# A change to a kernel

A Trainium2 kernel in raw Bass. Each change is traced through the code before it is run; then its result is given, and at the end why.

## The inputs

From the reference program:

~~~python
kernel_name = 'mk_gnn_ffn_d1_gnn_r8_1f9429'
~~~

The reference program's inputs, by name, type and shape:

~~~text
x: float32 [2500, 256]
src: int32 [42500]
dst: int32 [42500]
L0_gnn_Wq: float32 [256, 256]
L0_gnn_bq: float32 [256]
L0_gnn_Wk: float32 [256, 256]
L0_gnn_bk: float32 [256]
L0_gnn_Wv: float32 [256, 256]
L0_gnn_bv: float32 [256]
L0_gnn_Wskip: float32 [256, 256]
L0_gnn_bskip: float32 [256]
L0_gnn_gamma: float32 [256]
L0_gnn_beta_ln: float32 [256]
L0_ffn_W_gat: float32 [256, 16]
L0_ffn_att_src: float32 [4, 4]
L0_ffn_att_dst: float32 [4, 4]
L0_ffn_b_gat: float32 [16]
L0_ffn_ln_gamma: float32 [16]
L0_ffn_ln_beta: float32 [16]
L0_ffn_W1: float32 [4, 256, 512]
L0_ffn_b1: float32 [4, 512]
L0_ffn_W2: float32 [4, 512, 256]
L0_ffn_b2: float32 [4, 256]
L0_ffn_edge_index: int32 [2, 131072]
~~~

## The kernel

This version passes the check below. Parts that the changes do not touch are left out, as marked.

~~~python
from contextlib import ExitStack
import concourse.bass as bass
from concourse import mybir
from concourse.alu_op_type import AluOpType as ALU
F32 = mybir.dt.float32
BF16 = mybir.dt.bfloat16
I32 = mybir.dt.int32
U32 = mybir.dt.uint32
ACT = mybir.ActivationFunctionType
AX_X = mybir.AxisListType.X
ds = bass.ds
N = 2500
# ... lines 13 to 15 left out
T = 125
NT = N // T
SEG = 500
NSEG = N // SEG
# ... lines 20 to 23 left out
FC = F // 128
LN_EPS = 1e-5
# ... lines 26 to 47 stand in the diff
    ctx = ExitStack()
    with ctx:
        def sb(name, shape, dt=F32):
# ... lines 51 to 76 stand in the diff
        qT = QK[:, 0:KC * N].rearrange("p (k n) -> p k n", k=KC)
        kT = QK[:, KC * N:2 * KC * N].rearrange("p (k n) -> p k n", k=KC)
        S_all = QK[:, 0:H * N].rearrange("p (h n) -> p h n", h=H)
# ... lines 80 to 91 left out
        counts = sb("counts", [128, N])
        mask = sb("mask", [128, N], BF16)
        lnc = sb("lnc", [128, N])
        L = [sb(f"L{i}", [128, N]) for i in range(2)]
# ... lines 96 to 102 left out
        hid = sb("hid", [128, 2, FC, 128])
# ... lines 104 to 119 left out
        S = ctx.enter_context(nc.psum_tensor("S", [128, NSEG, 512], F32))
# ... lines 121 to 124 left out
        ints = [L[0][:, 0:1024].bitcast(I32), L[1][:, 0:1024].bitcast(I32)]
        rowkey = [counts[:, 0:1024], lnc[:, 0:1024]]
# ... lines 127 to 159 stand in the diff
        xn_ready = sem("xn_ready")
        xn_turned = sem("xn_turned")
        xt_ready = sem("xt_ready")
        proj_done = sem("proj_done")
        proj_kept = sem("proj_kept")
# ... lines 165 to 171 stand in the diff
            return {n: sem(f"{n}_{g}") for n in names}
        a = attention_sems("a")
# ... lines 174 to 194 left out
        passed = sem("passed")
        def wait_apart(eng, s, value):
# ... lines 197 to 206 stand in the diff
            sp.dma_start(X[0:T], x.rearrange("(t p) d -> p t d", p=T)).then_inc(x_loaded, 16)
            def weights(dst, src_ap, slow=False):
                sp.dma_start(dst, src_ap, allow_slow_non_contiguous=slow).then_inc(w_loaded, 16)
            def spread(row, p):
                return row.rearrange("(a n) -> a n", a=1).broadcast_to([p, row.shape[0]])
            weights(wqk[:, 0], Wq.rearrange("(k p) n -> p k n", p=128))
            weights(wqk[:, 1], Wk.rearrange("(k p) n -> p k n", p=128))
            weights(wvs[:, :, 0:D], Wv.rearrange("(k p) n -> p k n", p=128))
            weights(wvs[:, :, D:2 * D], Wskip.rearrange("(k p) n -> p k n", p=128))
# ... lines 216 to 218 left out
            weights(bqk[:, 1], bk.rearrange("(k p) -> p k", p=128), True)
            weights(wg_sb[:], Wgat.rearrange("(k p) n -> p k n", p=128))
            weights(rows_ln[:, 0], spread(gamma, 128))
            weights(rows_ln[:, 1], spread(beta, 128))
            weights(att[:, 0], spread(att_src.rearrange("h e -> (h e)"), 128))
            weights(att[:, 1], spread(att_dst.rearrange("h e -> (h e)"), 128))
            weights(gat_rows[:, 0], spread(b_gat, 128))
            weights(gat_rows[:, 1], spread(g_gamma, 128))
            weights(gat_rows[:, 2], spread(g_beta, 128))
# ... lines 228 to 287 stand in the diff
            sp.wait_ge(a["qk_done"], H * NT)
            sp.dma_start(S_all[0:T], s_rows.rearrange("h t p -> h (t p)").rearrange("(a h) n -> a h n", a=1)
                         .broadcast_to([T, H, N])).then_inc(s_loaded, 16)
            sp.wait_ge(a["av_done"], NSEG * H * NT)
            sp.wait_ge(a["y_ready"], NT)
# ... lines 293 to 301 stand in the diff
            sp.wait_ge(stored, 16 * NT)
        @block.gpsimd
        def _(pool):
            pool.memset(zeros, 0.0).then_inc(zeros_ready, 1)
            pool.iota(dummyrow[:, 0:512], pattern=[[1, 512]], base=DUMMY, channel_multiplier=0,
                      allow_small_or_imprecise_dtypes=True).then_inc(const_ready, 1)
            pool.iota(dummyrow[:, 512:1024], pattern=[[1, 512]], base=DUMMY, channel_multiplier=0,
                      allow_small_or_imprecise_dtypes=True).then_inc(const_ready, 1)
# ... lines 310 to 318 stand in the diff
            pool.memset(ones_row[:], 1.0).then_inc(const_ready, 1)
            pool.memset(qz[:], 0.0).then_inc(qz_zeroed, 1)
            pool.wait_ge(const_ready, 10)
            pool.affine_select(out=ident[:], in_=ident[:], compare_op=ALU.not_equal, fill=1.0, base=0,
                               pattern=[[-1, 128]], channel_multiplier=1).then_inc(const_ready, 1)
# ... lines 324 to 355 stand in the diff
            def turn(s):
                if not (first and s < 2):
                    pe.wait_ge(sems["kept"], n + s - 1)
                for j in range(TPS):
                    last = pe.transpose(TP[(vpar * NSEG + s) % 2][0:T, j * T:(j + 1) * T],
                                        tiles[vpar % len(tiles)][0:T, (TPS * s + j) * T:(TPS * s + j + 1) * T],
                                        ident[0:T, 0:T])
                last.then_inc(sems["turned"], 1)
            def sums(s):
                pe.wait_ge(sems["kept"], n + s + 1)
                if s == 0 and o_free is not None:
                    pe.wait_ge(sems["o_kept"], o_free)
# ... lines 368 to 372 left out
                last.then_inc(sems["av_done"], 1)
# ... lines 374 to 379 left out
        def keep_turned(act, sems, v, vpar, first, segs=range(NSEG)):
            for s in segs:
                n = NSEG * v + s
                act.wait_ge(sems["turned"], n + 1)
                if not (first and s < 4):
                    act.wait_ge(sems["av_done"], n - 3)
                act.activation(PT[0:T, (vpar * NSEG + s) % 4, :], TP[(vpar * NSEG + s) % 2][0:T, 0:SEG],
                               ACT.Copy).then_inc(sems["kept"], 1)
        def exps(act, sems, tiles, u, h):
            act.wait_ge(sems["nm_ready"], u + 1)
            act.activation(tiles[h % len(tiles)][0:T, :], tiles[h % len(tiles)][0:T, :], ACT.Exp, bias=nm[0:T, h:h + 1],
                           accum_out=den[0:T, h:h + 1]).then_inc(sems["exp_done"], 1)
        @block.tensor
# ... lines 393 to 401 stand in the diff
                last = pe.transpose(S[:, 1 + c // 4, (c % 4) * 128:(c % 4 + 1) * 128],
                                    rowkey[1][:, c * 128:(c + 1) * 128], ident[:])
            last.then_inc(keycols_done, 1)
            def project(t, first):
# ... lines 406 to 424 left out
                pe.matmul(S[0:T, 4, :], ones_row[:, 0:T], bvs[:, :], start=False, stop=True).then_inc(proj_done, 1)
# ... lines 426 to 429 left out
            def logits(t, h, wait_masked, lent):
                u = H * t + h
                pe.wait_ge(a["qz_ready"], u + 1)
                if wait_masked:
                    pe.wait_ge(a["masked"], u)
# ... lines 435 to 439 left out
                last.then_inc(a["qk_done"], 1)
# ... lines 441 to 457 left out
            def tile_a(t, first, second):
                for h in range(H):
                    lent = None
                    if h >= 2 and not first:
                        pe.wait_ge(a["masked"], H * t + h)
                    if h == 0 and not first and not second:
                        lent = (a["h_kept"], t - 1)
                    if h == 2 and not first:
                        epi1(t - 1)
                        lent = (a["y_ready"], t)
                    if h == 3 and not first:
                        epi2(t - 1)
                        lent = (a["xt2_ready"], t)
                    logits(t, h, not (first and h == 0), lent)
                    if not (first and h == 0):
                        v = H * t + h - 1
                        turn_and_sum(pe, a, L, v, h + 3, (h + 3) % 4, values_a, C, first and h == 1,
                                     None if first or (second and h == 0) else v - 3)
                if not first:
                    pe.wait_ge(a["masked"], H * t + H)
                    epi3(t - 1)
# ... lines 479 to 489 left out
            pe.transpose(S[0:H * NT, 0, 0:T], s_all[0:T].rearrange("p h t -> p (h t)"), ident[0:T, 0:T]).then_inc(s_turned, 1)
# ... lines 491 to 537 left out
            with pe.Fori(1, NT) as t:
                experts(t, False)
# ... lines 540 to 558 stand in the diff
                               bias=nmr[0:T, ds(t, 1)], scale=rs[0:T, ds(t, 1)]).then_inc(xn_ready, 1)
                act.wait_ge(xn_turned, t + 1)
                if not first:
                    act.wait_ge(proj_done, 2 * t)
                act.activation(xt[:], TP[0][:, 0:KC * T].rearrange("p (k n) -> p k n", k=KC), ACT.Copy).then_inc(xt_ready, 1)
                act.wait_ge(proj_done, 2 * t + 1)
                for w, dst_ap, sc in ((0, qT, 1.0), (1, kT, 1.0)):
                    for m in range(KC):
                        last = act.activation(dst_ap[:, m, ds(t * T, T)], S[:, 3, (w * KC + m) * T:(w * KC + m + 1) * T],
# ... lines 568 to 570 left out
                act.activation(VS[0:T].rearrange("p (w t d) -> p w t d", w=2, t=NT)[:, :, ds(t, 1), :]
                               .rearrange("p w t d -> p w (t d)"),
                               S[0:T, 4, :].rearrange("p (w d) -> p w d", w=2), ACT.Copy).then_inc(proj_kept, 1)
# ... lines 574 to 576 left out
            def copy_q(t, h, wait):
                r = (h % 2) * C
                if wait:
                    act.wait_ge(a["qk_done"], H * (t - 1) + h + 1)
                act.activation(qz[r:r + C, h, :], qT[r:r + C, h // 2, ds(t * T, T)], ACT.Copy, scale=QSCALE)\
                   .then_inc(a["qz_ready"], 1)
            def keep_sums(v, h, wait):
                act.wait_ge(a["av_done"], NSEG * (v + 1))
                if wait is not None:
                    act.wait_ge(a["epi1"], wait)
                act.activation(oT[0:C, h, :], O[0:C, h * T:(h + 1) * T], ACT.Copy).then_inc(a["o_kept"], 1)
            def logs(sems, t):
                act.wait_ge(sems["mask_ready"], t + 1)
                act.activation(counts[0:T], counts[0:T], ACT.Ln, bias=tiny[0:T]).then_inc(sems["ln_ready"], 1)
# ... lines 591 to 601 left out
            def tile_a(t, first, last):
                for h in range(H):
                    if h == 3 and not first:
                        turn_copy(t - 1)
                    if not (first and h == 0):
                        keep_turned(act, a, H * t + h - 1, h + 3, first and h == 1)
                    exps(act, a, L, H * t + h, h)
                    if not (first and h == 0):
                        second = isinstance(t, int) and t == 1 and h == 0
                        keep_sums(H * t + h - 1, (h + 3) % 4,
                                  None if first or second else (t if h else t - 1))
                    if not last:
                        copy_q(t + 1, h, True)
                    if h == 2 and not last:
                        logs(a, t + 1)
                    if h == 2 and not first:
                        gelu_of(t - 1)
# ... lines 619 to 633 left out
            act.activation(sT[0:H * NT, :], S[0:H * NT, 0, 0:T], ACT.Copy).then_inc(s_kept, 1)
# ... lines 635 to 664 left out
            def experts(t, first):
# ... lines 666 to 668 left out
                act.activation(xt[:], TP[0][:, 0:KC * T].rearrange("p (k n) -> p k n", k=KC), ACT.Copy).then_inc(e_xt, 1)
# ... lines 670 to 681 left out
        def _(v):
# ... lines 683 to 688 left out
            def make_keys(i, dst_i, src_i, P, width):
                key, tmp = rowkey[i][0:P, 0:width], rowtmp[i][0:P, 0:width]
                step(v.tensor_scalar(tmp, dst_i, float(N), None, ALU.min), keystep)
                step(v.tensor_scalar(key, src_i, float(N - 1), None, ALU.min), keystep)
                step(v.scalar_tensor_tensor(key, tmp, float(N), key, ALU.mult, ALU.add), keystep)
                spare = dummyrow[0:P, 0:width]
                outside = out_of_range[0:P, 0:width]
                step(v.tensor_scalar(outside, tmp, float(N), None, ALU.is_ge), keystep)
                step(v.tensor_tensor(tmp, spare, key, ALU.subtract), keystep)
                step(v.tensor_tensor(tmp, tmp, outside, ALU.mult), keystep)
# ... lines 699 to 732 stand in the diff
                if t < NT - 1:
                    step(v.bn_aggr(mv[0:T, t, :], stats[0:T]))
            v.bn_aggr(mv[0:T, NT - 1, :], stats[0:T]).then_inc(rs_ready, 1)
            v.wait_ge(dev_ready, 1)
# ... lines 737 to 758 stand in the diff
            def lnc_of(sems, t):
                v.wait_ge(sems["ln_ready"], t + 1)
                v.tensor_tensor(lnc[0:T], mask[0:T], counts[0:T], ALU.add).then_inc(sems["lnc_ready"], 1)
            def row_max(sems, u, t, tile_L, h, in0, warm, close_last):
                wait_apart(v, sems["lnc_ready"], t + 1)
                v.tensor_tensor_reduce(out=tile_L[0:T].rearrange("p (s n) -> p s n", s=NSEG), in0=in0,
                                       in1=lnc[0:T].rearrange("p (s n) -> p s n", s=NSEG), scale=1.0, scalar=NEG,
                                       op0=ALU.add, op1=ALU.max, accum_out=mx[0:T, h:h + 1]).then_inc(sems["masked"], 1)
                if close_last:
                    denominators(sems, t - 1)
                v.wait_ge(sems["masked"], u + 1)
                if warm:
                    v.wait_ge(sems["exp_done"], u - H + 1)
                v.tensor_scalar(nm[0:T, h:h + 1], mx[0:T, h:h + 1], NEG_FLOOR, -1.0, ALU.max, ALU.mult)\
                 .then_inc(sems["nm_ready"], 1)
            LINKS = 8
            def divide_a(t):
                v.wait_ge(a["epi1"], t + 1)
                skip = SK[0:T, ds(t, 1), :].rearrange("p a d -> p (a d)")
                for h in range(H):
                    last = v.scalar_tensor_tensor(y[0:T, h * C:(h + 1) * C], S[0:T, 0, h * C:(h + 1) * C],
                                                  rden[0:T, h:h + 1], skip[:, h * C:(h + 1) * C], ALU.mult, ALU.add)
                last.then_inc(a["y_ready"], 1)
            def finish_a(t):
                n = [0]
                def link(ins):
                    n[0] += 1
                    ins.then_inc(a["vs"], 1)
                    wait_apart(v, a["vs"], LINKS * t + n[0])
# ... lines 788 to 806 left out
            def keep_h(t):
# ... lines 808 to 810 left out
                for i in range(2):
                    last = v.tensor_tensor(prod[0:T, i], S[0:T, 0, 0:16], att[0:T, i], ALU.mult)
                last.then_inc(b["x2_ready"], 1)
                v.wait_ge(b["x2_ready"], t + 1)
                v.tensor_reduce(s_all[0:T, :, ds(t, 1)].rearrange("p h a -> p (h a)"),
                                prod[0:T, 0].rearrange("p (h e) -> p h e", h=H), AX_X, ALU.add)
                v.tensor_reduce(t_all[0:T, ds(t, 1), :].rearrange("p a h -> p (a h)"),
                                prod[0:T, 1].rearrange("p (h e) -> p h e", h=H), AX_X, ALU.add).then_inc(a["h_kept"], 1)
            def denominators(sems, t):
                v.wait_ge(sems["exp_done"], H * t + H)
                v.tensor_scalar(rden[0:T], den[0:T], 1e-16, None, ALU.add).then_inc(sems["summed"], 1)
# ... lines 822 to 828 stand in the diff
                    if h == 2 and not first:
                        divide_a(t - 1)
                    v.wait_ge(a["qk_done"], u + 1)
                    if not (first and h < 2):
                        v.wait_ge(a["turned"], NSEG * (u - 1))
                    row_max(a, u, t, L[h % 2], h, S[0:T, :, 0:SEG], not first, h == 0 and not first)
                    if h == 2 and not last:
                        mask_of(a, t + 1, False)
                    if h == 2 and not first:
                        finish_a(t - 1)
# ... lines 839 to 850 stand in the diff
            lnc_of(a, 0)
            tile_a(0, True, False)
            with v.Fori(1, NT - 1) as t:
                tile_a(t, False, False)
            tile_a(NT - 1, False, True)
            denominators(a, NT - 1)
            divide_a(NT - 1)
# ... lines 858 to 864 stand in the diff
            def read_sums(t):
                v.wait_ge(b["epi1"], t + 1)
                for h in range(H):
                    last = v.tensor_scalar(agg[0:T, ds(t, 1), h * NEXP:(h + 1) * NEXP].rearrange("p a e -> p (a e)"),
                                           S[0:T, 1, h * NEXP:(h + 1) * NEXP], rden[0:T, h:h + 1], None, ALU.mult)
                last.then_inc(b["agg_read"], 1)
            def tile_b(t, first, last):
                for h in range(H):
# ... lines 873 to 876 left out
                    v.tensor_scalar(e, S_all[0:T, h, :], t_all[0:T, ds(t, 1), h:h + 1].rearrange("p a b -> p (a b)"),
                                    None, ALU.add).then_inc(b["vs"], 1)
                    v.wait_ge(b["vs"], 2 * u + 1)
                    v.scalar_tensor_tensor(e, e, 0.2, e, ALU.mult, ALU.max).then_inc(b["vs"], 1)
                    v.wait_ge(b["vs"], 2 * u + 2)
# ... lines 882 to 885 left out
                    if h == 3 and not last:
                        v.wait_ge(b["masked"], u + 1)
# ... lines 888 to 915 left out
            v.tensor_scalar(nmr[0:T], var, 1.0 / 16, None, ALU.mult).then_inc(gvar, 1)
# ... lines 917 to 938 left out
            v.tensor_tensor(gate[0:T], score, over_cols(best, NEXP), ALU.subtract).then_inc(gmax, 1)
# ... lines 940 to 945 left out
            def norm_again(t):
                xrow = X[0:T, ds(t, 1), :].rearrange("p a d -> p (a d)")
                v.tensor_scalar(xn[0:T], xrow, mv[0:T, ds(t, 1), 0:1].rearrange("p a b -> p (a b)"),
                                rs[0:T, ds(t, 1)], ALU.subtract, ALU.mult).then_inc(e_xn, 1)
            def experts(t, first, last):
                xrow = X[0:T, ds(t, 1), :].rearrange("p a d -> p (a d)")
                for e in range(NEXP):
# ... lines 953 to 961 left out
                    v.tensor_tensor(z[0:T], S[0:T, 3 + e % 2, 0:D], b2_sb[0:T, e], ALU.add).then_inc(e_step, 1)
                    v.wait_ge(e_step, n + 1)
                    v.scalar_tensor_tensor(y[0:T], z[0:T], gate[0:T, ds(t, 1), e:e + 1].rearrange("p a b -> p (a b)"),
                                           xrow if e == 0 else y[0:T], ALU.mult, ALU.add).then_inc(e_step, 1)
# ... lines 966 to 988 left out
~~~

## The check

Each version is built for the chip and then run in the instruction-level simulator with its race detector on. The run must end, and the outputs must be finite and agree with the reference within bounds. A version can fail by a data race, a semaphore race, a deadlock, NaN or inf, wrong values, a read of memory that it has not written, or a refusal by the build. The simulator fills memory that was never written with NaN and refuses most reads of bytes that still belong to an earlier tile. The race detector takes semaphore waits and drains, with what follows from them, as order. Queue order serves between TensorE's matmuls and transposes, except in the row-tile case below; on another engine it does not order a compute instruction's write after an earlier compute instruction's read, whatever the distance. It also counts as data races, when nothing orders them, two engines on one PSUM bank and 32-partition quadrant, reads included; two matmuls from different row tiles of one tiling mode into one bank and quadrant; and two Pool instructions in which different Q7 cores both read or both write the same 16 partitions, the cores being counted from each operand's start partition. A wait on an engine's compute instruction covers its earlier compute instructions. Most reads of SBUF or PSUM bytes last written under another tensor's name are refused, padding included.

## Change 1, to the kernel above

~~~diff
--- before.py
+++ after.py
@@ -26,22 +26,19 @@
 NEG = -1e30
 NEG_FLOOR = -1e20
 QSCALE = C ** -0.5
-W = 4
+W = 2
 PA, PB = 125, 128
 EA, EB = 42500, 131072
 LA, LB = W * PA, W * PB
-GA, GB = EA // LA, EB // LB
+GPA, GPB = 10, 8
+CA, CB = W * GPA, W * GPB
+NBA, NBB = EA // (LA * GPA), EB // (LB * GPB)
 EARLIER = 4096.0
 DUMMY = N * N
 ROWS = N + 1
-BATCH = 5
-STEPS = GA // BATCH
-B_EARLY = (STEPS - 1) * BATCH
-B_TILE0 = BATCH
-B_TILE = (GB - B_EARLY - B_TILE0) // (NT - 1)
-assert GA % BATCH == 0 and B_EARLY + B_TILE0 + B_TILE * (NT - 1) == GB
-SLOTS = 2 * BATCH
-assert B_TILE < SLOTS
+RING_A, RING_B = 2, 3
+B_EARLY = NBB - RING_B * NT
+assert NBA % RING_A == 1 and RING_B <= B_EARLY <= RING_B + 1
 SEG_ORDER = [1, 2, 3, 4, 0]
 def build(nc, x, src_a, dst_a, Wq, bq, Wk, bk, Wv, bv, Wskip, bskip, gamma, beta, Wgat, att_src, att_dst,
           b_gat, g_gamma, g_beta, W1, b1, W2, b2, edge_index, out):
@@ -51,26 +48,28 @@
             return ctx.enter_context(nc.sbuf_tensor(name, shape, dt))
         def sem(name):
             return ctx.enter_context(nc.semaphore(name))
-        table_a = nc.dram_tensor("table_a", [ROWS * N, 1], F32).ap()
-        table_b = nc.dram_tensor("table_b", [ROWS * N, 1], F32).ap()
+        tables_a = [nc.dram_tensor(f"table_a{i}", [ROWS * N, 1], F32).ap() for i in range(2)]
+        tables_b = [nc.dram_tensor(f"table_b{i}", [ROWS * N, 1], F32).ap() for i in range(2)]
         keys_a = nc.dram_tensor("keys_a", [EA], F32).ap()
         keys_b = nc.dram_tensor("keys_b", [EB], F32).ap()
         s_rows = nc.dram_tensor("s_rows", [H, NT, T], F32).ap()
         ident = sb("ident", [128, 128])
         ones_row = sb("ones_row", [1, 128])
-        slot_a = sb("slot_a", [128, W])
-        slot_b = sb("slot_b", [128, W])
+        spare_a = sb("spare_a", [128, CA])
+        spare_b = sb("spare_b", [128, CB])
         order_a = sb("order_a", [128, W, LB], BF16)
         order_b = sb("order_b", [128, W, LB], BF16)
         eps = sb("eps", [128, 1])
         tiny = sb("tiny", [128, 1])
-        KA = sb("KA", [128, GA * W])
-        KB = sb("KB", [128, GB * W])
-        keyrow = sb("keyrow", [128, SLOTS, LB])
-        weight = sb("weight", [128, SLOTS, W])
-        cell = sb("cell", [128, SLOTS, W], U32)
-        shift = sb("shift", [128, W])
-        moved = sb("moved", [128, W])
+        KA = sb("KA", [128, NBA * CA])
+        KB = sb("KB", [128, NBB * CB])
+        keyrow_b = sb("keyrow_b", [128, RING_B, GPB * LB])
+        weight_a = sb("weight_a", [128, RING_A, CA])
+        weight_b = sb("weight_b", [128, RING_B, CB])
+        cell_a = sb("cell_a", [128, RING_A, CA], U32)
+        cell_b = sb("cell_b", [128, RING_B, CB], U32)
+        shift = sb("shift", [128, CA])
+        moved = sb("moved", [128, CA])
         X = sb("X", [128, NT, D])
         QK = sb("QK", [128, 2 * KC * N])
         VS = sb("VS", [128, 2 * NT * D])
@@ -127,33 +126,34 @@
         rowtmp = [counts[:, 1024:2048], lnc[:, 1024:2048]]
         dummyrow = mask[:, 0:2048].bitcast(F32)
         out_of_range = QK[:, 1024:2048]
-        equal = hid[:].rearrange("p a f n -> p (a f n)").bitcast(BF16).rearrange("p (c n) -> p c n", c=W)
-        spare_rows = keyrow[:].rearrange("p s n -> p (s n)")
+        equal = hid[:].rearrange("p a f n -> p (a f n)").bitcast(BF16).rearrange("p (c n) -> p c n", c=4)
+        keyrow_a = [counts, lnc]
+        spare_rows = keyrow_b[:].rearrange("p s n -> p (s n)")
         LB4 = [L[0], L[1], spare_rows[:, 0:N], spare_rows[:, N:2 * N]]
         zeros = PT[:, :, :].rearrange("p a b -> p (a b)")
+        QA = EA // 500
         const_ready = sem("const_ready")
         zeros_ready = sem("zeros_ready")
         ea_loaded = sem("ea_loaded")
         eb_loaded = sem("eb_loaded")
         x_loaded = sem("x_loaded")
         w_loaded = sem("w_loaded")
-        zero_a = sem("zero_a")
-        zero_b = sem("zero_b")
+        zero_a = [sem(f"zero_a{i}") for i in range(2)]
+        zero_b = [sem(f"zero_b{i}") for i in range(2)]
         keystep = sem("keystep")
         rowkeys_ready = sem("rowkeys_ready")
         keycols_done = sem("keycols_done")
         keycols_ready = sem("keycols_ready")
         keys_stored_a = sem("keys_stored_a")
         keys_stored_b = sem("keys_stored_b")
-        row_a = [sem(f"row_a{j}") for j in range(BATCH)]
-        row_b = [sem(f"row_b{j}") for j in range(BATCH)]
-        row_t = [sem(f"row_t{j}") for j in range(B_TILE)]
+        row_a = [sem(f"row_a{j}") for j in range(RING_A)]
+        row_b = [sem(f"row_b{j}") for j in range(RING_B)]
         step_a = sem("step_a")
         step_b = sem("step_b")
         cells_a = sem("cells_a")
         cells_b = sem("cells_b")
-        scattered_a = sem("scattered_a")
-        scattered_b = sem("scattered_b")
+        landed_a = [sem(f"landed_a{i}") for i in range(2)]
+        landed_b = [sem(f"landed_b{i}") for i in range(2)]
         vstep = sem("vstep")
         rs_ready = sem("rs_ready")
         dev_ready = sem("dev_ready")
@@ -165,7 +165,7 @@
         qz_zeroed = sem("qz_zeroed")
         block = ctx.enter_context(nc.Block())
         def attention_sems(g):
-            names = ["counts_loaded", "mask_ready", "ln_ready", "lnc_ready", "vs", "qk_done", "masked",
+            names = ["half_loaded", "counts_loaded", "mask_ready", "ln_ready", "lnc_ready", "vs", "qk_done", "masked",
                      "nm_ready", "exp_done", "turned", "kept", "av_done", "o_kept", "qz_ready",
                      "epi1", "y_ready", "gelu_done", "var_ready", "dev_done", "xn2_ready", "epi2", "xt2_ready",
                      "epi3", "h_kept", "agg_read", "summed", "x2_ready"]
@@ -197,10 +197,19 @@
             eng.wait_ge(s, value)
             if not isinstance(value, int):
                 eng.sem_inc(passed, 1)
+        def clear(eng, table, done):
+            eng.dma_start(table[0:N * N, :].rearrange("(p r n) o -> p r (n o)", p=T, n=2000),
+                          zeros[0:T, 0:2000].rearrange("p (o n) -> p o n", o=1)
+                          .broadcast_to([T, N * N // T // 2000, 2000])).then_inc(done, 16)
+            eng.dma_start(table[N * N:N * ROWS, :].rearrange("(p n) o -> p (n o)", p=T),
+                          zeros[0:T, 0:N // T]).then_inc(done, 16)
+        LANDED_A = [16 * W * (GPA + (NBA - 1) * GPA // 2), 16 * W * (NBA - 1) * GPA // 2]
+        ZEROS_B = NT + 1
+        LANDED_B = 16 * W * NBB * GPB // 2
         @block.sync
         def _(sp):
-            sp.dma_start(ints[0][0:GA, 0:LA], dst_a.rearrange("(q f) -> q f", q=GA)).then_inc(ea_loaded, 16)
-            sp.dma_start(ints[0][0:GA, 512:512 + LA], src_a.rearrange("(q f) -> q f", q=GA)).then_inc(ea_loaded, 16)
+            sp.dma_start(ints[0][0:QA, 0:500], dst_a.rearrange("(q f) -> q f", q=QA)).then_inc(ea_loaded, 16)
+            sp.dma_start(ints[0][0:QA, 512:1012], src_a.rearrange("(q f) -> q f", q=QA)).then_inc(ea_loaded, 16)
             edges_b = edge_index.rearrange("two (q f) -> two q f", q=128)
             sp.dma_start(ints[1][:, :], edges_b[1]).then_inc(eb_loaded, 16)
             sp.dma_start(QK[:, 0:1024].bitcast(I32), edges_b[0]).then_inc(eb_loaded, 16)
@@ -228,60 +237,59 @@
             for e in range(NEXP):
                 weights(b1_sb[:, e], b1[e].rearrange("(k p) -> p k", p=128), True)
             sp.wait_ge(zeros_ready, 1)
-            def clear(table, done):
-                view = table[0:N * N, :].rearrange("(p r n) o -> p r (n o)", p=T, n=2000)
-                sp.dma_start(view, zeros[0:T, 0:2000].rearrange("p (o n) -> p o n", o=1)
-                             .broadcast_to([T, N * N // T // 2000, 2000])).then_inc(done, 16)
-                sp.dma_start(table[N * N:N * ROWS, :].rearrange("(p n) o -> p (n o)", p=T),
-                             zeros[0:T, 0:N // T]).then_inc(done, 16)
-            clear(table_a, zero_a)
+            clear(sp, tables_a[0], zero_a[0])
             sp.wait_ge(rowkeys_ready, 1)
-            sp.dma_start(keys_a.rearrange("(q f) -> q f", q=GA), rowkey[0][0:GA, 0:LA]).then_inc(keys_stored_a, 16)
+            sp.dma_start(keys_a.rearrange("(q f) -> q f", q=QA), rowkey[0][0:QA, 0:500]).then_inc(keys_stored_a, 16)
             sp.wait_ge(rowkeys_ready, 2)
             sp.dma_start(keys_b.rearrange("(q f) -> q f", q=128), rowkey[1]).then_inc(keys_stored_b, 16)
+            def load_rows(keys, batch, dst, P, n, done):
+                row = keys[ds(batch * n, n)].rearrange("(a n) -> a n", a=1).broadcast_to([P, n])
+                sp.dma_start(dst, row).then_inc(done, 16)
+            def rows_a(batch, slot):
+                load_rows(keys_a, batch, keyrow_a[slot][0:PA, :], PA, GPA * LA, row_a[slot])
+            def rows_b(batch, slot):
+                load_rows(keys_b, batch, keyrow_b[:, slot, :], PB, GPB * LB, row_b[slot])
             sp.wait_ge(keys_stored_a, 16)
-            def load_row(keys, g, slot, P, Lg, done):
-                row = keys[ds(g * Lg, Lg)].rearrange("(a n) -> a n", a=1).broadcast_to([P, Lg])
-                sp.dma_start(keyrow[0:P, slot, 0:Lg], row).then_inc(done, 16)
-            for j in range(BATCH):
-                load_row(keys_a, j, j, PA, LA, row_a[j])
-            sp.wait_ge(zero_a, 32)
-            clear(table_b, zero_b)
             sp.wait_ge(keys_stored_b, 16)
-            for j in range(BATCH):
-                sp.wait_ge(cells_a, j + 1)
-                load_row(keys_a, BATCH + j, j, PA, LA, row_a[j])
-                load_row(keys_b, j, BATCH + j, PB, LB, row_b[j])
-            with sp.Fori(1, STEPS - 1) as i:
-                for j in range(BATCH):
-                    sp.wait_ge(cells_a, i * BATCH + j + 1)
-                    load_row(keys_a, (i + 1) * BATCH + j, j, PA, LA, row_a[j])
-                    sp.wait_ge(cells_b, (i - 1) * BATCH + j + 1)
-                    load_row(keys_b, i * BATCH + j, BATCH + j, PB, LB, row_b[j])
-            for j in range(BATCH):
-                sp.wait_ge(cells_b, B_EARLY - BATCH + j + 1)
-                load_row(keys_b, B_EARLY + j, BATCH + j, PB, LB, row_b[j])
-            sp.wait_ge(scattered_a, 16 * W * GA)
-            def load_counts(table, t, sems, user):
-                if user is not None:
-                    sp.wait_ge(sems["lnc_ready"], user)
-                sp.dma_start(counts[0:T, :], table[ds(t * T * N, T * N), :].rearrange("(p n) o -> p (n o)", p=T))\
-                  .then_inc(sems["counts_loaded"], 16)
-            load_counts(table_a, 0, a, None)
-            def tile_a(t, last):
-                for j in range(B_TILE):
-                    sp.wait_ge(cells_b, B_EARLY + B_TILE0 + B_TILE * (t - 1) - B_TILE + j + 1)
-                    load_row(keys_b, B_EARLY + B_TILE0 + B_TILE * (t - 1) + j, j, PB, LB, row_t[j])
-                    if j == 3 and not last:
-                        load_counts(table_a, t + 1, a, t + 1)
-            sp.wait_ge(cells_a, GA)
-            load_counts(table_a, 1, a, 1)
+            sp.wait_ge(keycols_done, 2)
+            for j in range(RING_A):
+                rows_a(j, j)
+            for j in range(RING_B):
+                rows_b(j, j)
+            with sp.Fori(1, (NBA - 1) // RING_A) as i:
+                for j in range(RING_A):
+                    sp.wait_ge(cells_a, RING_A * (i - 1) + j + 1)
+                    rows_a(RING_A * i + j, j)
+            sp.wait_ge(cells_a, NBA - RING_A)
+            rows_a(NBA - 1, 0)
+            def load_counts(tables, t, sems, built):
+                if built is not None:
+                    sp.wait_ge(sems["lnc_ready"], built)
+                sp.dma_start(counts[0:T, :], tables[0][ds(t * T * N, T * N), :].rearrange("(p n) o -> p (n o)", p=T))\
+                  .then_inc(sems["half_loaded"], 16)
+            sp.wait_ge(landed_a[0], LANDED_A[0])
+            sp.wait_ge(landed_a[1], LANDED_A[1])
+            load_counts(tables_a, 0, a, None)
+            load_counts(tables_a, 1, a, 1)
+            def tile_a(t, first, last):
+                if first:
+                    for n in range(B_EARLY - RING_B):
+                        sp.wait_ge(cells_b, n + 1)
+                        rows_b(RING_B + n, n)
+                for j in range(RING_B):
+                    n = B_EARLY + RING_B * t + j
+                    sp.wait_ge(cells_b, n - RING_B + 1)
+                    rows_b(n, (B_EARLY + j) % RING_B)
+                    if j == 1 and not first and not last:
+                        load_counts(tables_a, t + 1, a, t + 1)
+            tile_a(0, True, False)
             with sp.Fori(1, NT - 1) as t:
-                tile_a(t, False)
-            tile_a(NT - 1, True)
-            sp.wait_ge(scattered_b, 16 * W * GB)
+                tile_a(t, False, False)
+            tile_a(NT - 1, False, True)
+            sp.wait_ge(landed_b[0], LANDED_B)
+            sp.wait_ge(landed_b[1], LANDED_B)
             sp.wait_ge(a["lnc_ready"], NT)
-            load_counts(table_b, 0, b, None)
+            load_counts(tables_b, 0, b, None)
             sp.wait_ge(s_kept, 1)
             sp.dma_start(s_rows.rearrange("h t p -> (h t) p"), sT[0:H * NT, :]).then_inc(s_stored, 16)
             sp.wait_ge(s_stored, 16)
@@ -293,9 +301,9 @@
             sp.dma_start(w1_sb, W1.rearrange("e (k p) f -> p e k f", p=128)).then_inc(w1_loaded, 16)
             sp.dma_start(w2_sb, W2.rearrange("e (k p) d -> p e k d", p=128)).then_inc(w1_loaded, 16)
             sp.dma_start(b2_sb.rearrange("p e d -> p (e d)"), spread(b2.rearrange("e d -> (e d)"), 128)).then_inc(w1_loaded, 16)
-            load_counts(table_b, 1, b, 1)
+            load_counts(tables_b, 1, b, 1)
             with sp.Fori(1, NT - 1) as t:
-                load_counts(table_b, t + 1, b, t + 1)
+                load_counts(tables_b, t + 1, b, t + 1)
             with sp.Fori(0, NT) as t:
                 sp.wait_ge(e_step, 2 * NEXP * (t + 1))
                 sp.dma_start(out[ds(t * T, T), :], y[0:T, :]).then_inc(stored, 16)
@@ -310,9 +318,9 @@
             pool.memset(ident[:], 0.0).then_inc(const_ready, 1)
             pool.memset(order_a[:], 1.0).then_inc(const_ready, 1)
             pool.memset(order_b[:], 1.0).then_inc(const_ready, 1)
-            pool.iota(slot_a[:], pattern=[[PA, W]], base=DUMMY, channel_multiplier=1,
+            pool.iota(spare_a[:].rearrange("p (g c) -> p g c", c=W), pattern=[[0, GPA], [PA, W]], base=DUMMY, channel_multiplier=1,
                       allow_small_or_imprecise_dtypes=True).then_inc(const_ready, 1)
-            pool.iota(slot_b[:], pattern=[[PB, W]], base=DUMMY, channel_multiplier=1,
+            pool.iota(spare_b[:].rearrange("p (g c) -> p g c", c=W), pattern=[[0, GPB], [PB, W]], base=DUMMY, channel_multiplier=1,
                       allow_small_or_imprecise_dtypes=True).then_inc(const_ready, 1)
             pool.memset(eps[:], LN_EPS).then_inc(const_ready, 1)
             pool.memset(tiny[:], 1e-18).then_inc(const_ready, 1)
@@ -324,32 +332,60 @@
             for m, P in ((order_a, PA), (order_b, PB)):
                 pool.affine_select(out=m[:], in_=m[:], compare_op=ALU.is_ge, fill=EARLIER, base=0,
                                    pattern=[[-P, W], [1, LB]], channel_multiplier=-1).then_inc(const_ready, 1)
-            def scatter(table, g, slot, P, cells, landed, landed_base):
-                pool.wait_ge(cells, g + 1)
-                if landed_base is not None:
-                    wait_apart(pool, landed, landed_base)
-                for c in range(W):
-                    pool.indirect_dma_start(
-                        table, bass.IndirectOffsetOnAxis(ap=cell[0:P, slot, c:c + 1], axis=0),
-                        weight[0:P, slot, c:c + 1], None, bounds_check=ROWS * N - 1, oob_is_err=True,
-                        compute_op=ALU.add).then_inc(landed, 16)
-            pool.wait_ge(zero_a, 32)
-            for j in range(BATCH):
-                scatter(table_a, j, j, PA, cells_a, scattered_a, 16 * W * j if j else None)
-            pool.wait_ge(zero_b, 32)
-            for j in range(BATCH):
-                scatter(table_a, BATCH + j, j, PA, cells_a, scattered_a, 16 * W * (BATCH + j))
-                scatter(table_b, j, BATCH + j, PB, cells_b, scattered_b, 16 * W * j if j else None)
-            with pool.Fori(1, STEPS - 1) as i:
-                for j in range(BATCH):
-                    scatter(table_a, (i + 1) * BATCH + j, j, PA, cells_a, scattered_a, 16 * W * ((i + 1) * BATCH + j))
-                    scatter(table_b, i * BATCH + j, BATCH + j, PB, cells_b, scattered_b, 16 * W * (i * BATCH + j))
-            for j in range(BATCH):
-                scatter(table_b, B_EARLY + j, BATCH + j, PB, cells_b, scattered_b, 16 * W * (B_EARLY + j))
+            def scatter(tables, P, slot_cells, slot_weights, groups, landed, before):
+                for g in range(groups):
+                    i = g % len(tables)
+                    if before[i] is not None or g >= len(tables):
+                        wait_apart(pool, landed[i], 16 * W * (g // len(tables)) + (0 if before[i] is None else before[i]))
+                    for c in range(W * g, W * g + W):
+                        pool.indirect_dma_start(
+                            tables[i], bass.IndirectOffsetOnAxis(ap=slot_cells[0:P, c:c + 1], axis=0),
+                            slot_weights[0:P, c:c + 1], None, bounds_check=ROWS * N - 1, oob_is_err=True,
+                            compute_op=ALU.add).then_inc(landed[i], 16)
+            HALF_A, HALF_B = 16 * W * GPA // 2, 16 * W * GPB // 2
+            def scatter_a(batch, slot, fresh):
+                wait_apart(pool, cells_a, batch + 1)
+                done = (batch - 1) * HALF_A
+                scatter(tables_a, PA, cell_a[:, slot], weight_a[:, slot], GPA, landed_a,
+                        [done + 2 * HALF_A, None if fresh else done])
+            def scatter_b(batch, slot, fresh=False):
+                wait_apart(pool, cells_b, batch + 1)
+                scatter(tables_b, PB, cell_b[:, slot], weight_b[:, slot], GPB, landed_b,
+                        [None, None] if fresh else [batch * HALF_B] * 2)
+            def add_counts(tables, t, sems):
+                wait_apart(pool, sems["half_loaded"], 16 * (t + 1))
+                for n in range(2):
+                    pool.dma_start(counts[0:T, n * N // 2:(n + 1) * N // 2],
+                                   tables[1][ds(t * T * N, T * N), :].rearrange("(p n) o -> p (n o)", p=T)
+                                   [:, n * N // 2:(n + 1) * N // 2],
+                                   accum_op=ALU.add).then_inc(sems["counts_loaded"], 16)
+            pool.wait_ge(zero_a[0], 32)
+            wait_apart(pool, cells_a, 1)
+            scatter(tables_a[0:1], PA, cell_a[:, 0], weight_a[:, 0], GPA, landed_a[0:1], [None])
+            pool.wait_ge(zero_a[1], 32)
+            for j in range(RING_A):
+                scatter_a(1 + j, (1 + j) % RING_A, j == 0)
+            with pool.Fori(1, (NBA - 1) // RING_A) as i:
+                for j in range(RING_A):
+                    scatter_a(RING_A * i + 1 + j, (1 + j) % RING_A, False)
+            for i in range(2):
+                pool.wait_ge(zero_b[i], 16 * ZEROS_B)
+            for n in range(B_EARLY):
+                if n == 1:
+                    pool.wait_ge(landed_a[0], LANDED_A[0])
+                    pool.wait_ge(landed_a[1], LANDED_A[1])
+                    add_counts(tables_a, 0, a)
+                scatter_b(n, n % RING_B, n == 0)
+            def beside_tile(t, last):
+                if not last:
+                    add_counts(tables_a, t + 1, a)
+                for j in range(RING_B):
+                    scatter_b(B_EARLY + RING_B * t + j, (B_EARLY + j) % RING_B)
             with pool.Fori(0, NT - 1) as t:
-                for j in range(B_TILE):
-                    g = B_EARLY + B_TILE0 + B_TILE * t + j
-                    scatter(table_b, g, j, PB, cells_b, scattered_b, 16 * W * g)
+                beside_tile(t, False)
+            beside_tile(NT - 1, True)
+            with pool.Fori(0, NT) as t:
+                add_counts(tables_b, t, b)
         def turn_and_sum(pe, sems, tiles, v, vpar, h, src_tile, M, first, o_free):
             pe.wait_ge(sems["exp_done"], v + 1)
             n = NSEG * v
@@ -393,9 +429,9 @@
         def _(pe):
             pe.wait_ge(const_ready, CONSTANTS)
             pe.wait_ge(rowkeys_ready, 1)
-            for c in range(W):
-                last = pe.transpose(S[0:PA, 0, c * GA:(c + 1) * GA], rowkey[0][0:GA, c * PA:(c + 1) * PA],
-                                    ident[0:GA, 0:GA])
+            for c in range(4):
+                last = pe.transpose(S[0:PA, 0, c * QA:(c + 1) * QA], rowkey[0][0:QA, c * PA:(c + 1) * PA],
+                                    ident[0:QA, 0:QA])
             last.then_inc(keycols_done, 1)
             pe.wait_ge(rowkeys_ready, 2)
             for c in range(8):
@@ -540,19 +576,30 @@
         @block.scalar
         def _(act):
             act.wait_ge(keycols_done, 1)
-            act.activation(KA[0:PA].rearrange("p (q c) -> p c q", c=W),
-                           S[0:PA, 0, 0:W * GA].rearrange("p (c q) -> p c q", c=W), ACT.Copy).then_inc(keycols_ready, 1)
+            act.activation(KA[0:PA].rearrange("p (q c) -> p c q", c=4),
+                           S[0:PA, 0, 0:4 * QA].rearrange("p (c q) -> p c q", c=4), ACT.Copy).then_inc(keycols_ready, 1)
             act.wait_ge(keycols_done, 2)
             kb = KB[:].rearrange("p (q c) -> p c q", c=8)
             for i in range(2):
                 act.activation(kb[:, 4 * i:4 * i + 4, :], S[:, 1 + i, :].rearrange("p (c q) -> p c q", c=4),
                                ACT.Copy).then_inc(keycols_ready, 1)
+            act.wait_ge(zero_a[0], 32)
+            clear(act, tables_a[1], zero_a[1])
+            def clear_slice(t):
+                for i in range(2):
+                    act.dma_start(tables_b[i][ds(t * T * N, T * N), :].rearrange("(p r n) o -> p r (n o)", p=T, r=2),
+                                  zeros[0:T, 0:N // 2].rearrange("p (o n) -> p o n", o=1)
+                                  .broadcast_to([T, 2, N // 2])).then_inc(zero_b[i], 16)
+            for i in range(2):
+                act.dma_start(tables_b[i][N * N:N * ROWS, :].rearrange("(p n) o -> p (n o)", p=T),
+                              zeros[0:T, 0:N // T]).then_inc(zero_b[i], 16)
             act.wait_ge(const_ready, CONSTANTS)
             act.wait_ge(rs_ready, 1)
             act.activation(rs[0:T], mv[0:T, :, 1], ACT.Sqrt, bias=eps[0:T]).then_inc(dev_ready, 1)
             act.wait_ge(rs_ready, 2)
             act.wait_ge(w_loaded, 16 * 20)
             def project(t, first):
+                clear_slice(t)
                 if not first:
                     act.wait_ge(xn_turned, t)
                 act.activation(xn[0:T], X[0:T, ds(t, 1), :].rearrange("p a d -> p (a d)"), ACT.Identity,
@@ -699,34 +746,43 @@
                 v.tensor_tensor(key, key, tmp, ALU.add).then_inc(rowkeys_ready, 1)
                 v.wait_ge(rowkeys_ready, i + 1)
             v.wait_ge(ea_loaded, 32)
-            make_keys(0, ints[0][0:GA, 0:LA], ints[0][0:GA, 512:512 + LA], GA, LA)
+            make_keys(0, ints[0][0:QA, 0:500], ints[0][0:QA, 512:1012], QA, 500)
             v.wait_ge(eb_loaded, 32)
             make_keys(1, ints[1][:, :], QK[:, 0:1024].bitcast(I32), 128, 1024)
-            def compare(g, slot, K, order, spare, P, Lg, loaded, loaded_by, stepper, done, landed, landed_by, before):
+            def compare(batch, rows, K, order, spare, P, groups, loaded, loaded_by, stepper, cells, weights, done,
+                        landed, before):
                 v.wait_ge(loaded, loaded_by)
-                if landed is not None:
-                    v.wait_ge(landed, landed_by)
-                if before is not None:
-                    v.wait_ge(*before)
-                for c in range(W):
-                    last = v.scalar_tensor_tensor(equal[0:P, c, 0:Lg], keyrow[0:P, slot, 0:Lg], K[0:P, ds(g * W + c, 1)],
-                                                  order[0:P, c, 0:Lg], ALU.is_equal, ALU.mult,
-                                                  accum_out=weight[0:P, slot, c:c + 1])
-                v.tensor_tensor(shift[0:P], spare[0:P], K[0:P, ds(g * W, W)], ALU.subtract).then_inc(stepper, 1)
-                v.wait_ge(stepper, 2 * g + 1)
-                v.scalar_tensor_tensor(moved[0:P], weight[0:P, slot, :], EARLIER, shift[0:P], ALU.is_ge, ALU.mult)\
+                for s, value in landed:
+                    v.wait_ge(s, value)
+                for s, value in before:
+                    v.wait_ge(s, value)
+                n, width = W * groups, W * P
+                for c in range(n):
+                    g = c // W
+                    if c >= 4:
+                        v.wait_ge(stepper, batch * (n + 2) + c - 3)
+                    v.scalar_tensor_tensor(equal[0:P, c % 4, 0:width], rows[0:P, g * width:(g + 1) * width],
+                                           K[0:P, ds(batch * n + c, 1)], order[0:P, c % W, 0:width],
+                                           ALU.is_equal, ALU.mult, accum_out=weights[0:P, c:c + 1])\
+                     .then_inc(stepper, 1)
+                v.wait_ge(stepper, batch * (n + 2) + n)
+                v.tensor_tensor(shift[0:P, 0:n], spare[0:P], K[0:P, ds(batch * n, n)], ALU.subtract).then_inc(stepper, 1)
+                v.wait_ge(stepper, batch * (n + 2) + n + 1)
+                v.scalar_tensor_tensor(moved[0:P, 0:n], weights[0:P], EARLIER, shift[0:P, 0:n], ALU.is_ge, ALU.mult)\
                  .then_inc(stepper, 1)
-                v.wait_ge(stepper, 2 * g + 2)
-                v.tensor_tensor(cell[0:P, slot, :], moved[0:P], K[0:P, ds(g * W, W)], ALU.add).then_inc(done, 1)
-            def compare_a(g, j, batch, first, before):
-                compare(g, j, KA, order_a, slot_a, PA, LA, row_a[j], 16 * (batch + 1), step_a, cells_a,
-                        None if first else scattered_a, 16 * W * (g - BATCH + 1), before)
-            def compare_b(g, j, batch, first, before):
-                compare(g, BATCH + j, KB, order_b, slot_b, PB, LB, row_b[j], 16 * (batch + 1), step_b, cells_b,
-                        None if first else scattered_b, 16 * W * (g - BATCH + 1), before)
-            v.wait_ge(keycols_ready, 1)
-            for j in range(BATCH):
-                compare_a(j, j, 0, True, (cells_a, j) if j else None)
+                v.wait_ge(stepper, batch * (n + 2) + n + 2)
+                v.tensor_tensor(cells[0:P], moved[0:P, 0:n], K[0:P, ds(batch * n, n)], ALU.add).then_inc(done, 1)
+            def compare_a(batch, slot, turn, landed, before):
+                compare(batch, keyrow_a[slot], KA, order_a, spare_a, PA, GPA, row_a[slot], 16 * (turn + 1), step_a,
+                        cell_a[:, slot], weight_a[:, slot], cells_a, landed, before)
+            def compare_b(batch, slot, turn, landed, before):
+                compare(batch, keyrow_b[:, slot], KB, order_b, spare_b, PB, GPB, row_b[slot], 16 * (turn + 1), step_b,
+                        cell_b[:, slot], weight_b[:, slot], cells_b, landed, before)
+            A_FIRST = 16 * W * GPA
+            A_HALF, B_HALF = A_FIRST // 2, 16 * W * GPB // 2
+            v.wait_ge(keycols_ready, 3)
+            compare_a(0, 0, 0, [], [])
+            compare_a(1, 1, 0, [], [(cells_a, 1)])
             v.wait_ge(x_loaded, 16)
             for t in range(NT):
                 step(v.bn_stats(stats[0:T], X[0:T, t, :]))
@@ -737,22 +793,20 @@
             step(v.reciprocal(rs[0:T], rs[0:T]))
             step(v.tensor_tensor(nmr[0:T], mv[0:T, :, 0], rs[0:T], ALU.mult))
             v.tensor_scalar(nmr[0:T], nmr[0:T], -1.0, None, ALU.mult).then_inc(rs_ready, 1)
-            v.wait_ge(keycols_ready, 3)
-            for j in range(BATCH):
-                compare_a(BATCH + j, j, 1, False, (cells_b, j) if j else (cells_a, BATCH))
-                compare_b(j, j, 0, True, (cells_a, BATCH + j + 1))
-            with v.Fori(1, STEPS - 1) as i:
-                for j in range(BATCH):
-                    compare_a((i + 1) * BATCH + j, j, i + 1, False, (cells_b, i * BATCH + j))
-                    compare_b(i * BATCH + j, j, i, False, (cells_a, (i + 1) * BATCH + j + 1))
-            def compare_early(j):
-                compare_b(B_EARLY + j, j, STEPS - 1, False, (cells_b, B_EARLY + j))
-            def compare_t(t, j):
-                g = B_EARLY + B_TILE0 + B_TILE * (t - 1) + j
-                compare(g, j, KB, order_b, slot_b, PB, LB, row_t[j], 16 * t, step_b, cells_b,
-                        scattered_b, 16 * W * (g - B_TILE + 1), (cells_b, g))
+            compare_b(0, 0, 0, [], [(cells_a, 2)])
+            compare_b(1, 1, 0, [], [(cells_b, 1)])
+            compare_b(2, 2, 0, [], [(cells_b, 2)])
+            compare_a(2, 0, 1, [(landed_a[0], A_FIRST)], [(cells_b, 3)])
+            def sent_a(batch):
+                return [(landed_a[0], A_FIRST + (batch - 2) * A_HALF), (landed_a[1], (batch - 2) * A_HALF)]
+            with v.Fori(1, (NBA - 1) // RING_A) as i:
+                compare_a(RING_A * i + 1, 1, i, sent_a(RING_A * i + 1), [(cells_a, RING_A * i + 1)])
+                compare_a(RING_A * i + 2, 0, i + 1, sent_a(RING_A * i + 2), [(cells_a, RING_A * i + 2)])
+            def compare_late(batch, slot, turn):
+                sent = (batch - RING_B + 1) * B_HALF
+                compare_b(batch, slot, turn, [(landed_b[0], sent), (landed_b[1], sent)], [(cells_b, batch)])
             def mask_of(sems, t, first):
-                v.wait_ge(sems["counts_loaded"], 16 * (t + 1))
+                v.wait_ge(sems["counts_loaded"], 32 * (t + 1))
                 if not first:
                     v.wait_ge(sems["lnc_ready"], t)
                 v.tensor_scalar(mask[0:T], counts[0:T], 0.0, NEG, ALU.is_equal, ALU.mult).then_inc(sems["mask_ready"], 1)
@@ -822,7 +876,7 @@
                 v.wait_ge(sems["summed"], 2 * t + 1)
                 v.reciprocal(rden[0:T], rden[0:T]).then_inc(sems["summed"], 1)
                 v.wait_ge(sems["summed"], 2 * t + 2)
-            PLACES = {0: range(0, 2), 1: range(2, 4), 2: range(4, 6), 3: range(6, B_TILE)}
+            PLACES = {0: 0, 1: 1, 2: None, 3: 2}
             def tile_a(t, first, last):
                 for h in range(H):
                     u = H * t + h
@@ -839,12 +893,13 @@
                     if h == 3 and not last:
                         v.wait_ge(a["masked"], u + 1)
                         lnc_of(a, t + 1)
-                    if first:
-                        for j in ([0, 1], [2], [3], [4])[h]:
-                            compare_early(j)
-                    else:
-                        for j in PLACES[h]:
-                            compare_t(t, j)
+                    if first and h == 0:
+                        for n in range(RING_B, B_EARLY):
+                            compare_late(n, n - RING_B, 1)
+                    j = PLACES[h]
+                    if j is not None:
+                        n = B_EARLY + j
+                        compare_late(RING_B * t + n, n % RING_B, t + n // RING_B)
                 if not first:
                     keep_h(t - 1)
             mask_of(a, 0, True)
@@ -858,7 +913,7 @@
             finish_a(NT - 1)
             keep_h(NT - 1)
             def diagonal(t):
-                v.wait_ge(b["counts_loaded"], 16 * (t + 1))
+                v.wait_ge(b["counts_loaded"], 32 * (t + 1))
                 block_t = counts[0:T, ds(t * T, T)]
                 v.tensor_tensor(block_t, block_t, ident[0:T, 0:T], ALU.add).then_inc(b["y_ready"], 1)
                 v.wait_ge(b["y_ready"], t + 1)
~~~

### Trace

1. Hunks in order.
- Constants: W 4→2, batches of GPA=10 and GPB=8 groups, RING_A=2, RING_B=3.
- Tensors: two DRAM tables per graph; `spare_*`, `keyrow_b`, `weight_*`, `cell_*`.
- Views and semaphores: `keyrow_a = [counts, lnc]`; `landed_*`, `zero_*` as pairs; `half_loaded`.
- `clear` is hoisted; sync loads rows by batch and half of the counts.
- Pool scatters over two tables and adds the second half with `accum_op`.
- PE transposes use QA. ACT clears tables.
- Vector's `compare`, waits and `PLACES` change.

2. Constants. LA=250, LB=256, NBA=42500/2500=17, NBB=131072/2048=64, B_EARLY=64-60=4. The assert holds: 17%2=1 and 3≤4≤4. `KA` is 17·20=340 = 4·QA with QA=85; `KB` is 64·16=1024. `keyrow_b` is 24 KiB against 20 KiB for the old `keyrow`, while `order_a` and `order_b` drop from 4 KiB to 1 KiB each, so space falls. Semaphores: `row_t` (nine) and five of the row names go, about six arrive; the count falls.

3. Do K columns match row segments? `KA` column q·4+c holds key 500q+125c+p. Group G uses columns 2G and 2G+1, which is key 250G+125c'+p, matching `rows[0:P, g*width:(g+1)*width]` in `keyrow_a`. For B, column 2G+c' is key 256G+128c'+p. `order[0:P, c % W, 0:width]` is addressed the same way. Spare cells are DUMMY+position in the group, up to DUMMY+255, inside ROWS·N and below 2^24. An out-of-range key at position j has DUMMY+f with f≡j in its group, so it cannot meet another position's spare cell. The Trainium skill's DMA page requires destination indices to be unique within one DMA; the first equal key keeps the count and the rest move, over both columns of a group.

4. Reuse inside `compare`. A batch adds n+2 to the stepper. At c=4 the wait is base+1, so compare 0 has finished before `equal[..., 0, ...]` is rewritten; c=19 waits base+16, compare 15. `moved` waits base+n+1, `cells` base+n+2. Across batches, `before` waits the preceding batch's cells. The odd join is compare_late(3), whose `before` holds only `(cells_b, 3)`, after compare_a(16). Vector already waited on all of batch 16's stepper counts, covering `equal` and `shift`; `moved` is read by the op that raises cells_a to 17, and `counts_loaded` in `mask_of` follows landed_a, hence cells_a=17. Ordered.

5. Do `counts` and `lnc` as row buffers overwrite live row keys? Sync waits both `keys_stored` values, `rowkeys_ready` 2 and `keycols_done` 2 before `rows_a(j, j)`, so DMA, Vector and PE readers have ended. Loop i=1: rows 2 and 3 wait cells_a 1 and 2; i=7: rows 14 and 15 wait 13 and 14; row 16 waits 15. Vector's turns: batch 3 slot 1 turn 1, batch 4 slot 0 turn 2, batch 16 slot 0 turn 8. Each agrees with the number of loads of its slot.

6. Scatter A counts. Batch 0 puts 20 DMAs into table 0: 320. Batch 1 has before=[320, None]; g=0 waits 320, g=3 waits landed_a[1]≥32. Batch 2 has [480, 160]. Last totals: 320+16·160=2880 and 2560, equal to LANDED_A=[2880, 2560]. Slot reuse: batch 3 waits 480 and 160, batch 1 landed. Could batch 2's increments fill that early? Its first group on each table waits exactly those values before issuing, so no.

7. Scatter B. HALF_B=128; batch n waits n·128 on each table, and compare_late(n) waits (n-2)·128, which is batch n-3. LANDED_B=8192=64·128. Pool's last batch is 4+3·19+2=63.

8. Clearing. ACT reads `zeros`, which is `PT`; `act.activation(PT[...])` later writes it. Is the write held behind the last slice? zero_b gets 1+20 DMAs per table, 336=16·ZEROS_B, and Pool waits it before scatter_b(0) and thus before add_counts(0). `keep_turned` follows turned, exp_done, nm_ready, lnc_ready, mask_ready and counts_loaded, hence that wait. Pool's memset precedes ACT's reads through zero_a[0], whose DMAs follow `zeros_ready`. Slice shape 125·2·1250 is 125 rows of 2500. The tail is 125·20. All of both tables is cleared.

9. Counts in halves. Sync's plain load raises half_loaded by 16; Pool waits that and adds table 1 in two column halves of 1250, 32 per tile; `mask_of` and `diagonal` wait 32(t+1). The DMA page says accumulate belongs to SWDGE, so Pool is legal, and says an earlier DMA to those bytes must be waited by semaphore: `wait_apart(pool, sems["half_loaded"], 16 * (t + 1))` does so. The next load waits lnc_ready, after all readers of `counts`. Tables_b[1] is complete because sync waits landed_b[1] before half_loaded.

10. Deadlock at the start. Vector runs A0, A1, the norm statistics, B0–B2, then A2 waiting landed_a[0]=320; Pool needs only zero_a[0] and cells_a 1 for that, and ACT's clear for zero_a[1] needs only zero_a[0]. Rows B0–B2 are issued before sync's A loop. ACT's projections, which zero_b needs, depend on PE, weights and rs_ready, not on scatters, in the printed lines.

11. Deadlock in tile 0. Sync's load_counts(1) waits lnc_ready 1, produced before tile_a(0); rows 3 to 6 then wait cells_b 1, 2, 3, 4. Vector h=0 does B3 (batch 0 landed) and B4 (batch 1 landed; Pool did add_counts(0) first, already satisfied). h=1 does B5. At h=2 `mask_of(a, 1)` needs counts_loaded 64: Pool's add_counts(1) comes after scatter_b(3), whose cells came in h=0. At h=3 lnc_of(1) precedes B6, needing row 6 (cells_b 4) and batch 3 landed. It runs.

12. Middle tile 1: sync rows 7 and 8 wait cells_b 5 and 6, load_counts(2) waits lnc_ready 2 from tile 0, row 9 waits 7. Vector's mask_of(2) at h=2 needs Pool past scatters 4–6, whose cells date from tile 0. Tile 18 loads and adds counts 19; tile 19 adds none. Turn t+n//3: batch 7 slot 1 turn 2, the third load of that slot. B phase: twenty loads and twenty adds.

13. Operands: `compare` reads fp32 and bf16 SBUF from partition 0 and writes SBUF; PE output is 340 columns of one bank. The iota pattern with step 0 is a source pattern, its output distinct. `hid`'s other users and the users of aliases stand in left-out lines; nothing printed conflicts.

14. No fault was found. The riskiest new access is the accumulating DMA onto `counts` after sync's load; the half_loaded wait closes it, and lnc_ready closes its reuse. Next is PT as zero source, closed by Pool's zero_b wait. The residual risk lies in unseen lines and in builder rules for the new operands. The forecast is a pass.

Verdict before the run: it passes the check (chance of passing: 77 in 100).

### Result

The version passed the check.

## Why change 1 passed

A near version failed with a data race:

~~~text
RaceCondition: Single-core race (core 0)
WRITE(hid) without proper synchronization with prior op WRITE(hid) which is DVE instruction #16, but this WRITE is only synchronized with DVE instructions through #15.
[cut]
~~~

From that version to this one:

~~~diff
--- before.py
+++ after.py
@@ -760,10 +760,11 @@
                 for c in range(n):
                     g = c // W
+                    if c >= 4:
+                        v.wait_ge(stepper, batch * (n + 2) + c - 3)
                     v.scalar_tensor_tensor(equal[0:P, c % 4, 0:width], rows[0:P, g * width:(g + 1) * width],
                                            K[0:P, ds(batch * n + c, 1)], order[0:P, c % W, 0:width],
                                            ALU.is_equal, ALU.mult, accum_out=weights[0:P, c:c + 1])\
                      .then_inc(stepper, 1)
-                    if c % 4 == 3 and c + 1 < n:
-                        v.wait_ge(stepper, batch * (n + 2) + c - 2)
+                v.wait_ge(stepper, batch * (n + 2) + n)
                 v.tensor_tensor(shift[0:P, 0:n], spare[0:P], K[0:P, ds(batch * n, n)], ALU.subtract).then_inc(stepper, 1)
                 v.wait_ge(stepper, batch * (n + 2) + n + 1)
~~~

The easiest place to break is the four-deep `equal` buffer (a view of `hid`), written at index `c % 4` by 20 compares per A batch and 16 per B batch. Compare c rewrites the part that compare c-4 wrote. The line `v.wait_ge(stepper, batch * (n + 2) + c - 3)` under `if c >= 4` waits for exactly c-3 increments of the batch, so compare c-4 is complete: c=4 waits base+1, c=5 base+2, c=19 base+16.

The near version waited only at `c % 4 == 3`, for base+c-2. At c=3 that is base+1, which covers compare 0. Compare 4 was then safe, but compare 5 rewrote compare 1's part with no wait for base+2. The message fits: a WRITE of `hid` against DVE instruction #16, ordered only through #15. The pair is likely compares 1 and 5.

The deciding rule comes from the check's statement and the message: two Vector writes to one place need a wait or an explicit drain, not queue order.

The other added wait, `batch * (n + 2) + n` before `shift`, is not what the message names. `moved`, which reads the weights, already waits base+n+1, a count that includes every compare.

The trace in hindsight. The forecast was right. Step 4 decided it: base+1 at c=4 and base+16 at c=19 recount correctly. The near version had the first in place, but it lacked base+2 before compare 5 and had only base+13 before compare 19.

Step 10 is false in two words. "ACT's clear for zero_a[1] needs only zero_a[0]": ACT first waits `keycols_done` 1 and 2. "Pool needs only zero_a[0] and cells_a 1": Pool also passes `pool.wait_ge(const_ready, 10)`. Neither waits on a scatter, so its conclusion stands.

The other numbers recount. Steps 10 and 13 rested partly on left-out lines. The pass settles for the checker the doubts on accumulating DMA, on `PT` as zero source and on build rules; it settles nothing about the chip.

To carry over. When Vector instructions rotate through a small scratch buffer, check for every iteration, not just the first after a wrap, that the wait value covers the writer whose part is being reused.
